# A change to a kernel

A Trainium2 kernel in raw Bass. Each change is traced through the code before it is run; then its result is given, and at the end why.

## The inputs

From the reference program:

~~~python
kernel_name = 'mk_vit_tower_d1_tok_img1024_r4_007efb'
~~~

The reference program's inputs, by name, type and shape:

~~~text
x: float32 [64, 3, 96, 96]
L0_tok_W: float32 [256, 768]
L0_tok_b: float32 [256]
L0_attn_g1: float32 [256]
L0_attn_b1: float32 [256]
L0_attn_Wa: float32 [256, 256]
L0_attn_ba: float32 [256]
L0_attn_Wb: float32 [256, 256]
L0_attn_bb: float32 [256]
L0_attn_Wc: float32 [256, 256]
L0_attn_bc: float32 [256]
L0_attn_g2: float32 [256]
L0_attn_b2: float32 [256]
L0_attn_W1: float32 [256, 1024]
L0_attn_bm1: float32 [1024]
L0_attn_W2: float32 [1024, 256]
L0_attn_bm2: float32 [256]
L0_ffn_w_q: float32 [256, 2048]
L0_ffn_bn_gamma: float32 [2048]
L0_ffn_bn_beta: float32 [2048]
L0_ffn_keys: float32 [8, 64, 2, 128]
L0_ffn_down_embed: float32 [4096, 256]
L0_ffn_up_embed: float32 [4096, 256]
~~~

## The kernel

This version passes the check below. Parts that the changes do not touch are left out, as marked.

~~~python
from contextlib import ExitStack
import numpy as np
import concourse.bass as bass
from concourse import mybir
ALU = mybir.AluOpType
ACT = mybir.ActivationFunctionType
AX_X = mybir.AxisListType.X
F32 = mybir.dt.float32
F16 = mybir.dt.float16
U32 = mybir.dt.uint32
P = 128
IMAGES, SEQ, DIM, PATCH = 64, 36, 256, 768
TOKENS = IMAGES * SEQ
TILES = TOKENS // P
HALVES = 2
BT = 3
BLK = BT * P
BPH = TILES // HALVES // BT
HT = BT * BPH
DC = DIM // P
KC = PATCH // P
HID = 1024
HC = HID // P
HEADS, NKEYS, TOPK = 8, 64, 8
PH = 2 * HEADS
QC = PH * P
PICKS = HEADS * TOPK
EA, EB = 128, 32
GB = 2
GT = GB * P
NBLK = TOKENS // GT
TURN_FIRST, TURN_AT = 11, 5
UP_FIRST = EB - 4
BQ = EB // 2
PAIRS = P // 2
PCH = PAIRS // 2
W_SCALE = 2.0 ** 15
EPS = 1e-5
STEPS = [("Y", 0), ("Y", 1), ("tG", 0), ("Y", 2), ("tG", 1), ("G", 0), ("tG", 2), ("G", 1), ("C", 0),
         ("G", 2), ("tM", 0), ("C", 1), ("Ma", 0), ("tM", 1), ("C", 2), ("Mb", 0), ("Ma", 1), ("tM", 2),
         ("Mb", 1), ("tF", 0), ("Ma", 2), ("S", 0), ("R", 0), ("Mb", 2), ("tF", 1), ("R", 1), ("tF", 2),
         ("R", 2)]
ROW_STEPS = [("Y", 0), ("Y", 1), ("Y", 2), ("G", 0), ("C", 0), ("G", 1), ("C", 1), ("G", 2), ("C", 2),
             ("M", 0), ("M", 1), ("M", 2)]
def numbered(*kinds):
    order = [s for s in STEPS if s[0] in kinds]
    return {s: n for n, s in enumerate(order)}, len(order)
ROW_USE, ROW_USES = numbered("Y", "Mb", "S")
COL_USE, COL_USES = numbered("tG", "tM", "tF", "C")
COLS_USE, COLS_USES = numbered("tG", "tM")
FREE_USE, FREES = numbered("tF", "C")
OUT_USE = {}
_n = 0
for _s in STEPS:
    if _s[0] in ("G", "Ma"):
        OUT_USE[_s] = _n
        _n += 3 * DC if _s[0] == "G" else HC
OUT_USES = _n
OB = 3
LOOP_CHAIN = 42
TOPK_LINKS, HOT_LINKS = 12, 4
assert OUT_USES % OB == 0
def vit_tower_kernel(nc, t):
    ctx = ExitStack()
    with ctx:
        def sem(name):
            return ctx.enter_context(nc.semaphore(name))
        def sb(name, shape, dt=F32):
            return ctx.enter_context(nc.sbuf_tensor(name, shape, dt))
        ps = ctx.enter_context(nc.psum_tensor("ps", [P, 8, 512], F32))
        down_w = sb("down_w", [P, DC, EB, EA])
        ident = sb("ident", [P, P])
        row_exp = sb("row_exp", [P, PICKS])
        neg_half = sb("neg_half", [P, PH])
        ARENA = 38144
        arena = sb("arena", [P, ARENA])
        at = [0]
        def carve(*shape, dt=F32):
            n = int(np.prod(shape)) // (2 if dt == F16 else 1)
            v = arena[:, at[0]:at[0] + n]
            at[0] += n
            assert at[0] <= ARENA, at[0]
            if dt != F32:
                v = v.bitcast(dt)
            if len(shape) == 2:
                v = v.rearrange("p (a b) -> p a b", a=shape[0])
            elif len(shape) == 3:
                v = v.rearrange("p (a b c) -> p a b c", a=shape[0], b=shape[1])
            elif len(shape) == 4:
                v = v.rearrange("p (a b c d) -> p a b c d", a=shape[0], b=shape[1], c=shape[2])
            return v
# ... lines 92 to 101 left out
        resid = carve(BPH, BT, DIM)
# ... lines 103 to 107 left out
        feat = carve(BPH, DC, BLK)
# ... lines 109 to 122 left out
        at[0] = 0
        up_w = carve(EB, DIM)
        iota_a = carve(EA, PCH, dt=F16)
        assert at[0] <= acts_at
        at[0] = acts_at
        acts = carve(2, EB, GT)
        hot_a = carve(2, EA, PCH, dt=F16)
        hot_b_hi = carve(2, 2 * EB, PCH, dt=F16)
        hot_b_lo = carve(2, 2 * EB, PCH, dt=F16)
        sims = carve(PH * NKEYS)
        pair_sums = carve(HEADS, TOPK * TOPK)
        out_row = carve(2, DIM)
        res_row = carve(2, DIM)
        picked = sims[:, :].rearrange("p (n j) -> p n j", j=TOPK)
        feat2 = sb("feat2", [P, 2, DC, GT])
        w_sim = sb("w_sim", [P, DC, PH * NKEYS])
# ... lines 139 to 150 left out
        mean_c = sb("mean_c", [P, DC])
# ... lines 152 to 155 left out
        q_scale = sb("q_scale", [P, PH])
        q_shift = sb("q_shift", [P, PH])
        q_tmp = sb("q_tmp", [P, PH])
        iota8 = sb("iota8", [P, TOPK])
        spare = sb("spare", [P, 1])
        zero_w = sb("zero_w", [P, P])
        iota_row = sb("iota_row", [P, EA], F16)
# ... lines 163 to 178 left out
        def row_slot(j):
            return ps[:, j // 2, (j % 2) * DIM:(j % 2) * DIM + DIM]
        def back_slot(j):
            return ps[:, 2 + j // 2, (j % 2) * DIM:(j % 2) * DIM + DIM]
        def col_slot(c):
            return ps[:, 2 + c, 0:BLK]
        def out_slot(n):
            return ps[:, 4 + n % OB, 0:BLK]
        moments = ps[:, 7, :]
        folded = ps[:, 2:6, :].rearrange("p a b -> p (a b)")
# ... lines 189 to 192 left out
        s_bar = sem("barrier_tables_in")
        s_tab = sem("down_table_in")
        s_up = sem("up_table_in")
        s_first_patch = [sem(f"first_patches_in{j}") for j in range(BT)]
        s_gatew = sem("gate_weights_in")
        s_mlpw = sem("mlp_weights_in")
        s_qw = sem("query_weights_in")
# ... lines 200 to 218 left out
        s_first = sem("first_column_ready")
# ... lines 220 to 226 left out
        s_bact = sem("barrier_act")
        s_qvf = sem("query_moment_free")
        s_f2 = [sem("features2_in0"), sem("features2_in1")]
        s_res = [sem("resid_in0"), sem("resid_in1")]
        s_sim = sem("sims_ready")
        s_simf = sem("sims_free")
        s_d = sem("down_ready")
        s_a = sem("acts_ready")
# ... lines 235 to 245 left out
        s_st = [sem("stored0"), sem("stored1")]
        block = ctx.enter_context(nc.Block())
        @block.sync
        def _(sp):
# ... lines 250 to 255 left out
            sp.dma_start(w_mlp1, t["w_mlp1"]).then_inc(s_mlpw, 16)
            sp.dma_start(w_mlp2, t["w_mlp2"]).then_inc(s_mlpw, 16)
            sp.dma_start(w_q, t["w_q"]).then_inc(s_qw, 16)
            sp.dma_start(down_w[:, :, :, :], t["down"]).then_inc(s_tab, 16)
            for k in range(BPH):
                sp.wait_ge(s_row, BT * (ROW_USE["Y", k] + 1))
                if k == 0:
# ... lines 263 to 282 left out
            for k in range(BPH):
                sp.wait_ge(s_sp2[k], 16 * (HALVES + 1))
                sp.wait_ge(s_sp1[k], 16 * (HALVES + 1))
            for r in range(2):
                sp.dma_start(res_row[:, r], t["resid"][:, r, :]).then_inc(s_res[r], 16)
            def block2(i, par, last):
                for r in range(2):
                    T = 2 * i + r
                    sp.wait_ge(s_of, T + 3)
                    sp.dma_start(t["out"][:, bass.ds(T, 1) if not isinstance(T, int) else slice(T, T + 1), :],
                                 out_row[:, r:r + 1, :]).then_inc(s_st[r], 16)
                    if not last:
                        sp.dma_start(res_row[:, r:r + 1, :],
                                     t["resid"][:, bass.ds(T + 2, 1) if not isinstance(T, int) else slice(T + 2, T + 3), :]) \
                            .then_inc(s_res[r], 16)
            def load2(i, par):
                sp.wait_ge(s_d, 16 * (i - 1))
                off = i * GT
                sp.dma_start(feat2[:, par], t["feat"][:, :, bass.ds(off, GT) if not isinstance(i, int) else slice(off, off + GT)]) \
                    .then_inc(s_f2[par], 16)
            for i in range(2):
                sp.wait_ge(s_sim, GB * (i + 1))
# ... lines 305 to 311 left out
            for i in range(NBLK - 3, NBLK):
                block2(i, i % 2, i == NBLK - 1)
            for r in range(2):
                sp.wait_ge(s_st[r], 16 + 16 * NBLK)
        @block.gpsimd
        def _(pool):
            chain = [0]
            def link(ins):
                chain[0] += 1
                ins.then_inc(s_pool, 1)
                pool.wait_ge(s_pool, chain[0])
            link(pool.memset(ident[:, :], 0.0))
            pool.affine_select(out=ident[:, :], in_=ident[:, :], compare_op=ALU.not_equal, fill=1.0,
                               base=0, pattern=[[-1, P]], channel_multiplier=1).then_inc(s_const, 1)
            pool.memset(row_exp[:, :], float(np.exp(1.0))).then_inc(s_const, 1)
            pool.memset(neg_half[:, :], -0.5).then_inc(s_const, 1)
            pool.iota(iota8[:, :], pattern=[[1, TOPK]], base=0, channel_multiplier=0,
                      allow_small_or_imprecise_dtypes=True).then_inc(s_const, 1)
            pool.iota(iota_row[:, :], pattern=[[1, EA]], base=0, channel_multiplier=0,
                      allow_small_or_imprecise_dtypes=True).then_inc(s_const, 1)
            pool.wait_ge(s_const, 5)
            def rstd_step(n):
                pool.wait_ge(s_var, n)
                pool.tensor_tensor(rstd[:, :], var_eps[:, :], neg_half[:, 0:BT], ALU.pow).then_inc(s_rstd, 1)
            with pool.Fori(0, HALVES) as hf:
                nv = [0]
                per_v = 4 * BPH
                def rstd_next():
                    nv[0] += 1
                    rstd_step(hf * per_v + nv[0])
                def centre(k):
                    pool.wait_ge(s_xn, hf * BPH + k + 1)
                    if k == 0:
                        pool.wait_ge(s_rowf, (hf * ROW_USES + ROW_USE["S", 0] + 2) * BT)
                    pool.tensor_tensor(centred[:, k], normed[:, k],
                                       shift.unsqueeze(1).to_broadcast([P, BT, DIM]), ALU.subtract) \
                        .then_inc(s_cen, 1)
                for kind, k in ROW_STEPS:
                    if kind == "Y":
                        rstd_next()
                        rstd_next()
                    elif kind == "C":
                        rstd_next()
                        pool.wait_ge(s_h2, hf * BPH + k + 1)
                        a = resid[:, k]
                        pool.tensor_tensor(a, a, embed[:, k], ALU.add).then_inc(s_pool, 1)
                        pool.wait_ge(s_pool, hf * BPH + k + 1 + chain[0])
                        pool.tensor_tensor(a, a, mlp_bias.unsqueeze(1).to_broadcast([P, BT, DIM]), ALU.add) \
                            .then_inc(s_base, 1)
                    elif kind == "M":
                        if k == 2:
                            centre(0)
                            centre(1)
                        rstd_next()
                centre(2)
                assert nv[0] == per_v
            pool.wait_ge(s_b, 4)
            pool.tensor_tensor(q_scale[:, :], q_vare[:, :], neg_half[:, :], ALU.pow).then_inc(s_bpool, 1)
            def exps_step(T):
                pool.wait_ge(s_ex, T + 1)
                pool.tensor_tensor(exps[:, :], row_exp[:, :], exps_in[:, :], ALU.pow).then_inc(s_e, 1)
            with pool.Fori(0, TILES) as T:
                exps_step(T)
        @block.scalar
        def _(act):
            loads = [("tok_b", tok_bias), ("pos", pos_row), ("mlp_b2", mlp_bias)]
            for name, dst in loads:
                act.dma_start(dst, t[name].to_broadcast([P, DIM])).then_inc(s_bp, 16)
            for name, dst in [("col_par", col_par[:, :, :]), ("gate_b", gate_bias[:, :, :]),
                              ("mlp_b1", hid_bias[:, :]), ("bn_par", bn_par[:, :, :])]:
# ... lines 382 to 386 left out
            with act.Fori(0, HALVES) as hf:
                for kind, k in STEPS:
# ... lines 389 to 404 left out
                    elif kind == "Ma":
                        for n in range(HC):
                            act.wait_ge(s_out, hf * OUT_USES + OUT_USE[kind, k] + n + 1)
                            nc.scalar.activation(hidden[:, n, :], out_slot(OUT_USE[kind, k] + n), ACT.Gelu,
                                                 bias=hid_bias[:, n:n + 1]).then_inc(s_outf, 1)
                    elif kind == "tF":
                        act.wait_ge(s_col, hf * COL_USES + COL_USE[kind, k] + 1)
                        act.wait_ge(s_sp2[k], hf * 16 + 16)
                        for c in range(DC):
                            ins = nc.scalar.activation(feat[:, k, c, :], col_slot(c), ACT.Copy,
                                                       accum_out=sums[:, c, bass.ds(hf * BPH + k, 1)])
                        ins.then_inc(s_colf, 1)
                        if k == 0:
                            act.wait_ge(s_colf, hf * FREES + FREE_USE[kind, k] + 2)
                            nc.scalar.activation(first_col[:, bass.ds(hf, 1), :],
                                                 feat[:, 0, :, 0:1].rearrange("p c o -> p o c"),
                                                 ACT.Copy).then_inc(s_first, 1)
                    elif kind == "S":
                        act.wait_ge(s_row, (hf * ROW_USES + ROW_USE[kind, 0] + 1) * BT)
                        nc.scalar.activation(shift, row_slot(0), ACT.Copy).then_inc(s_rowf, BT)
            def copy_turned(T):
                act.wait_ge(s_v, T + 1)
                for m in range(2):
                    p0 = m * PAIRS
                    ins = nc.scalar.activation(
                        turned[p0:p0 + PAIRS, :, :],
                        ps[p0:p0 + PAIRS, 6, 0:3 * P].rearrange("p (c n) -> p c n", c=3)[:, :, p0:p0 + PAIRS],
                        ACT.Copy)
                ins.then_inc(s_tv, 1)
            def gelus(i, par, first, end):
                for q in range(first, end):
                    act.wait_ge(s_d, 16 * i + q + 1)
                    nc.scalar.activation(acts[:, par, 2 * q:2 * q + 2, :],
                                         ps[:, q % 2, :].rearrange("p (b n) -> p b n", b=2),
                                         ACT.Gelu_apprx_tanh).then_inc(s_a, 1)
            act.wait_ge(s_cen, HALVES * BPH)
            gelus(0, 0, 0, BQ)
            act.wait_ge(s_bpe, 2)
            nc.scalar.activation(w_sim[:, :, :].rearrange("p c n -> p (c n)"), folded, ACT.Copy).then_inc(s_bact, 1)
            for k in range(BPH):
                act.wait_ge(s_sp1[k], 16 * (HALVES + 1))
                act.wait_ge(s_sp2[k], 16 * (HALVES + 1))
            gelus(1, 1, 0, TURN_FIRST)
            copy_turned(0)
            gelus(1, 1, TURN_FIRST, BQ)
            copy_turned(1)
            gelus(2, 0, 0, TURN_AT)
            copy_turned(2)
            gelus(2, 0, TURN_AT, BQ // 2)
            def full_block(i, par, more):
                copy_turned(2 * i + 1)
                gelus(i + 1, 1 - par, BQ // 2, BQ // 2 + TURN_AT)
                copy_turned(2 * i + 2)
                gelus(i + 1, 1 - par, BQ // 2 + TURN_AT, BQ)
                if more:
                    gelus(i + 2, par, 0, BQ // 2)
            with act.Fori(1, NBLK - 2, 2) as i:
                for n in range(2):
                    full_block(i + n, 1 - n, True)
            full_block(NBLK - 2, 1, False)
            copy_turned(TILES - 1)
        @block.tensor
        def _(pe):
# ... lines 468 to 476 left out
                def cols_free(step):
                    order = [x for x in STEPS if x in COL_USE]
                    before = order[order.index(step) - 1]
                    if before in COLS_USE:
                        pe.wait_ge(s_colsb, hf * COLS_USES + COLS_USE[before] + 1)
                    elif step == order[0]:
                        pe.wait_ge(s_colf, hf * FREES + 1)
                    else:
                        pe.wait_ge(s_colf, hf * FREES + FREE_USE[before] + 2)
                def turn(src, kind, k, ready):
                    pe.wait_ge(ready, hf * BPH + k + 1)
                    cols_free((kind, k))
                    for c in range(DC):
                        for j in range(BT):
                            ins = nc.tensor.transpose(col_slot(c)[:, j * P:(j + 1) * P],
                                                      src[:, k, j, c * P:(c + 1) * P], ident[:, :])
                    ins.then_inc(s_col, 1)
                def rows_free(kind, k, j):
                    pe.wait_ge(s_rowf, (hf * ROW_USES + ROW_USE[kind, k]) * BT + max(j + 1, 2))
# ... lines 496 to 561 left out
            def down(i, par, first, end):
                for q in range(first, end):
                    pe.wait_ge(s_a, 16 * i + q + 1)
                    for b in range(2):
                        for c in range(DC):
                            ins = nc.tensor.matmul(ps[:, q % 2, b * GT:(b + 1) * GT], down_w[:, c, 2 * q + b, :],
                                                   feat2[:, par, c, :], start=(c == 0), stop=(c == DC - 1))
                    ins.then_inc(s_d, 1)
            pe.sem_inc(s_a, 2)
            pe.wait_ge(s_tab, 16)
            pe.wait_ge(s_rowf, (HALVES * ROW_USES + 1) * BT)
            pe.wait_ge(s_b, 2)
            for c in range(DC):
                ins = nc.tensor.matmul(back_slot(0)[:, c * P:(c + 1) * P], delta[:, c:c + 1].to_broadcast([P, P]),
                                       ident[:, :], start=True, stop=True)
            ins.then_inc(s_bpe, 1)
            pe.wait_ge(s_f2[0], 16)
            down(0, 0, 0, 4)
            pe.wait_ge(s_qw, 16)
            pe.wait_ge(s_b, 3)
            for h in range(PH):
# ... lines 583 to 585 left out
                    ins = nc.tensor.matmul(ps[:, 4 + h % OB, 0:DIM + 1], w_q[:, c, h * P:(h + 1) * P],
                                           cov[:, c, :], start=(c == 0), stop=(c == DC - 1))
                ins.then_inc(s_mom, 1)
            down(0, 0, 4, BQ)
            pe.wait_ge(s_b, 6)
            pe.wait_ge(s_bar, 32)
            for c in range(DC):
# ... lines 593 to 608 left out
            def sim(i, par, tiles):
                for r in tiles:
                    pe.wait_ge(s_simf, 2 * i + r + 1)
                    for n in range(2):
                        for c in range(DC):
                            ins = nc.tensor.matmul(ps[:, 4 + n, :], feat2[:, par, c, r * P:(r + 1) * P],
                                                   w_sim[:, c, n * 512:(n + 1) * 512],
                                                   start=(c == 0), stop=(c == DC - 1))
                    ins.then_inc(s_sim, 1)
            def turn_picks(i, r):
                pe.wait_ge(s_pk, 2 * i + r + 1)
                pe.wait_ge(s_vf, 2 * i + r + 1)
                for m in range(3):
                    ins = nc.tensor.transpose(ps[:, 6, m * P:(m + 1) * P],
                                              picks[:, r, m, :, :].rearrange("p a b -> p (a b)"), ident[:, :])
                ins.then_inc(s_v, 1)
            def spread(i, r, between=None):
                for ch in range(PAIRS // 8):
                    if ch % 4 == 0:
                        pe.wait_ge(s_oh, (2 * i + r) * 2 + ch // 4 + 1)
                    pe.wait_ge(s_gf, (2 * i + r) * 8 + ch + 1)
                    for p in range(8):
                        tt = (ch % 4) * 8 + p
                        o = ps[:, 2 + ch % 2, p * 2 * EB:(p + 1) * 2 * EB]
                        nc.tensor.matmul(o, hot_a[:, ch // 4, :, tt], hot_b_hi[:, ch // 4, :, tt],
                                         start=True, stop=False)
                        ins = nc.tensor.matmul(o, hot_a[:, ch // 4, :, tt], hot_b_lo[:, ch // 4, :, tt],
                                               start=False, stop=True)
                    ins.then_inc(s_g, 1)
                    if between and ch % 2:
                        up(*between, UP_FIRST + ch // 2, UP_FIRST + ch // 2 + 1)
            def up(i, par, r, first, end):
                if first == 0:
                    pe.wait_ge(s_gf, (2 * i + r) * 8 + 8 + 2)
                    pe.wait_ge(s_of, 2 * i + r + 2)
                for b in range(first, end):
                    ins = nc.tensor.matmul(ps[:, 7, r * DIM:(r + 1) * DIM], acts[:, par, b, r * P:(r + 1) * P],
                                           up_w[:, b, :], start=(b == 0), stop=(b == EB - 1))
                if end == EB:
                    ins.then_inc(s_o, 1)
            sim(0, 0, [0])
            pe.wait_ge(s_f2[1], 16)
            down(1, 1, 0, 1)
            sim(0, 0, [1])
            down(1, 1, 1, TURN_FIRST)
# ... lines 654 to 660 left out
            sim(1, 1, [0])
            up(0, 0, 1, 0, UP_FIRST)
            sim(1, 1, [1])
            pe.wait_ge(s_f2[0], 32)
            down(2, 0, 0, TURN_AT)
            turn_picks(1, 0)
            down(2, 0, TURN_AT, BQ // 2)
            def full_block(i, par, loads):
                other = 1 - par
                spread(i, 0, (i - 1, other, 1))
                turn_picks(i, 1)
                up(i, par, 0, 0, UP_FIRST)
                spread(i, 1, (i, par, 0))
                sim(i + 1, other, [0])
                up(i, par, 1, 0, UP_FIRST)
                sim(i + 1, other, [1])
                down(i + 1, other, BQ // 2, BQ // 2 + TURN_AT)
                turn_picks(i + 1, 0)
                down(i + 1, other, BQ // 2 + TURN_AT, BQ)
                if loads is not None:
                    pe.wait_ge(s_f2[par], loads)
                    down(i + 2, par, 0, BQ // 2)
            with pe.Fori(1, NBLK - 2, 2) as i:
                for n in range(2):
                    full_block(i + n, 1 - n, i * 8 + (24 if n == 0 else 40))
            full_block(NBLK - 2, 1, None)
            last = NBLK - 1
            spread(last, 0, (last - 1, 1, 1))
            turn_picks(last, 1)
# ... lines 690 to 693 left out
        def _(dve):
            V = nc.vector
            V.memset(zero_w[:, :], 0.0).then_inc(s_dve, 1)
            def take_wait():
                return V.memset(spare[:, :], 0.0)
            for k in range(BPH):
                dve.sem_inc(s_sp1[k], 16)
            for r in range(2):
                dve.sem_inc(s_st[r], 16)
            dve.wait_ge(s_bp, 48)
            V.tensor_tensor(tok_bias, tok_bias, pos_row, ALU.add).then_inc(s_b, 1)
            dve.wait_ge(s_b, 1)
            with dve.Fori(0, HALVES) as hf:
                n_chain = [0]
                n_var = [0]
                def link(ins):
                    n_chain[0] += 1
                    ins.then_inc(s_dve, 1)
                    dve.wait_ge(s_dve, hf * LOOP_CHAIN + 1 + n_chain[0])
                def norm(src, dst, done):
                    for j in range(BT):
                        ins = V.bn_stats(stats[:, j, :], src[:, j, :])
                    link(ins)
                    take_wait()
                    for j in range(BT):
                        ins = V.bn_aggr(mv[:, j, :], stats[:, j, :])
                    link(ins)
                    V.tensor_scalar(var_eps[:, :], mv[:, :, 1], EPS, None, ALU.add).then_inc(s_var, 1)
                    n_var[0] += 1
                    dve.wait_ge(s_rstd, hf * (4 * BPH) + n_var[0])
                    for j in range(BT):
                        ins = V.tensor_scalar(dst[:, j, :], src[:, j, :], mv[:, j, 0:1], rstd[:, j:j + 1],
                                              ALU.subtract, ALU.mult)
                    if done is None:
                        link(ins)
                    else:
                        ins.then_inc(done, 1)
                for kind, k in ROW_STEPS:
# ... lines 732 to 764 left out
                        dve.wait_ge(s_colf, hf * FREES + FREE_USE[kind, k] + 2)
                        norm(resid[:, k], normed[:, k], s_h2)
                    elif kind == "M":
                        dve.wait_ge(s_base, hf * BPH + k + 1)
                        for j in range(BT):
                            dve.wait_ge(s_row, (hf * ROW_USES + ROW_USE["Mb", k]) * BT + max(j + 1, 2))
                            V.tensor_tensor(embed[:, k, j, :], row_slot(j), resid[:, k, j, :], ALU.add) \
                                .then_inc(s_rowf, 1)
# ... lines 773 to 776 left out
            done = [1 + HALVES * LOOP_CHAIN]
            def link(ins):
                done[0] += 1
                ins.then_inc(s_dve, 1)
                dve.wait_ge(s_dve, done[0])
            dve.wait_ge(s_colf, HALVES * FREES + 1)
            link(V.tensor_reduce(mean_c[:, :], sums[:, :, :], AX_X, ALU.add))
            link(V.tensor_scalar(mean_c[:, :], mean_c[:, :], 1.0 / TOKENS, None, ALU.mult))
            V.tensor_tensor(delta[:, :], mean_c[:, :], first_col[:, 0, :], ALU.subtract).then_inc(s_b, 1)
            dve.wait_ge(s_b, 2)
            dve.wait_ge(s_bpe, 1)
            dve.wait_ge(s_mom, HALVES * BPH)
            for c in range(DC):
                ins = V.tensor_scalar(outer[:, c, :], back_slot(0), delta[:, c:c + 1], None, ALU.mult)
            link(ins)
            link(V.tensor_copy(cov[:, :, DIM], mean_c[:, :]))
            V.scalar_tensor_tensor(out=cov[:, :, 0:DIM], in0=moments.rearrange("p (c n) -> p c n", c=DC),
                                   scalar=1.0 / TOKENS, in1=outer, op0=ALU.mult, op1=ALU.subtract) \
                .then_inc(s_b, 1)
            dve.wait_ge(s_bar, 32)
            dve.wait_ge(s_par, 16 * 4)
            for h in range(PH):
                dve.wait_ge(s_mom, HALVES * BPH + h + 1)
                if h:
                    dve.wait_ge(s_qvf, h)
# ... lines 802 to 859 left out
            def experts(r, lk):
                key_x, key_y = keys_xy[:, 0, :], keys_xy[:, 1, :]
                lk(V.tensor_scalar(upper[:, :], key_y, float(EB), None, ALU.is_ge))
                V.scalar_tensor_tensor(out=picks[:, r, 0, :, :],
                                       in0=key_x.unsqueeze(1).to_broadcast([P, 2, PICKS]), scalar=2.0,
                                       in1=upper[:, :].unsqueeze(1).to_broadcast([P, 2, PICKS]),
                                       op0=ALU.mult, op1=ALU.add)
                lk(V.scalar_tensor_tensor(out=picks[:, r, 1, 0, :], in0=upper[:, :], scalar=-float(EB),
                                          in1=key_y, op0=ALU.mult, op1=ALU.add))
                V.tensor_scalar(picks[:, r, 1, 1, :], picks[:, r, 1, 0, :], float(EB), None, ALU.add)
            def weights(T, r, lk):
                dve.wait_ge(s_e, T + 1)
                e3 = exps[:, :].rearrange("p (h k) -> p h k", h=HEADS)
                lk(V.tensor_reduce(norm_z[:, :], e3, AX_X, ALU.add))
                lk(V.reciprocal(inv_z[:, :], norm_z[:, :]))
                for m in range(2):
                    ins = V.scalar_tensor_tensor(out=picks[:, r, 2, m, :].rearrange("p (h k) -> p h k", h=HEADS),
                                                 in0=e3, scalar=W_SCALE,
                                                 in1=inv_z[:, :].unsqueeze(2).to_broadcast([P, HEADS, TOPK]),
                                                 op0=ALU.mult, op1=ALU.mult)
                ins.then_inc(s_pk, 1)
# ... lines 881 to 898 left out
            def products(i, par, r):
                dve.wait_ge(s_a, 16 * i + 16 + 2)
                for ch in range(PAIRS // 8):
                    dve.wait_ge(s_g, (2 * i + r) * 8 + ch + 1)
                    a = acts[:, par, :, r * P:(r + 1) * P].rearrange("p b (m t) -> p m b t", m=2)[
                        :, :, :, ch * 8:(ch + 1) * 8]
                    g = ps[:, 2 + ch % 2, :].rearrange("p (t m b) -> p m b t", m=2, b=EB)
                    V.tensor_tensor(a, a, g, ALU.mult).then_inc(s_gf, 1)
            def final(i, r):
                T = 2 * i + r
                dve.wait_ge(s_o, T + 1)
                dve.wait_ge(s_res[r], 16 * i + 16)
                dve.wait_ge(s_st[r], 16 * i + 16)
                V.scalar_tensor_tensor(out=out_row[:, r, :], in0=ps[:, 7, r * DIM:(r + 1) * DIM],
                                       scalar=1.0 / W_SCALE, in1=res_row[:, r, :], op0=ALU.mult,
                                       op1=ALU.add).then_inc(s_of, 1)
            def linker(first):
                n = [0]
                def lk(ins):
                    n[0] += 1
                    ins.then_inc(s_dve, 1)
                    dve.wait_ge(s_dve, first + n[0])
                return lk, n
            lk, n = linker(start_chain)
            def choices(i, par, lk):
                top_keys(2 * i + 2, lk)
                top_pairs(lk)
                experts(0, lk)
                top_keys(2 * i + 3, lk)
                weights(2 * i + 2, 0, lk)
                top_pairs(lk)
                experts(1, lk)
                hots(2 * i + 2, lk)
                weights(2 * i + 3, 1, lk)
# ... lines 933 to 947 left out
            def full_block(i, par, lk):
                products(i, par, 0)
                final(i - 1, 1)
                hots(2 * i + 1, lk)
                products(i, par, 1)
                final(i, 0)
                choices(i, par, lk)
# ... lines 955 to 970 left out
def kernel(x, L0_tok_W, L0_tok_b, L0_attn_g1, L0_attn_b1, L0_attn_Wa, L0_attn_ba, L0_attn_Wb, L0_attn_bb,
# ... lines 972 to 975 left out
    def rows(w):
        w = np.asarray(w)
        return w.reshape(-1, P, w.shape[1]).transpose(1, 0, 2)
    def columns(v):
        return np.asarray(v).reshape(-1, P).T
# ... lines 981 to 987 left out
    arrays = {
# ... lines 989 to 1000 left out
        "w_q_t": rows(w_q.T),
        "bn_par": np.stack([columns(L0_ffn_bn_gamma), columns(L0_ffn_bn_beta)], axis=1),
        "keys_t": np.asarray(L0_ffn_keys).transpose(3, 2, 0, 1).reshape(P, PH, NKEYS),
        "down": np.asarray(L0_ffn_down_embed).T.reshape(DC, P, EA, EB).transpose(1, 0, 3, 2),
        "up": np.asarray(L0_ffn_up_embed).reshape(EA, EB, DIM),
    }
    arrays = {"in_" + k: np.ascontiguousarray(v) for k, v in arrays.items()}
    nc = bacc.Bacc("TRN2", target_bir_lowering=False, num_devices=1)
    t = {k[3:]: nc.dram_tensor(k, v.shape, mybir.dt.from_np(v.dtype), kind="ExternalInput").ap()
         for k, v in arrays.items()}
    t["resid"] = nc.dram_tensor("resid_dram", (P, TILES, DIM), F32, kind="Internal").ap()
    t["feat"] = nc.dram_tensor("feat_dram", (P, DC, TOKENS), F32, kind="Internal").ap()
    out = nc.dram_tensor("out", (TOKENS, DIM), F32, kind="ExternalOutput").ap()
# ... lines 1014 to 1018 left out
~~~

## The check

Each version is built for the chip and then run in the instruction-level simulator with its race detector on. The run must end, and the outputs must be finite and agree with the reference within bounds. A version can fail by a data race, a semaphore race, a deadlock, NaN or inf, wrong values, a read of memory that it has not written, or a refusal by the build. The simulator fills memory that was never written with NaN and refuses most reads of bytes that still belong to an earlier tile.

## Change 1, to the kernel above

~~~diff
--- before.py
+++ after.py
@@ -34,8 +34,10 @@
 BQ = EB // 2
 PAIRS = P // 2
 PCH = PAIRS // 2
+X_SCALE = 2.0 ** 11
 W_SCALE = 2.0 ** 15
 EPS = 1e-5
+EXPONENT = 0x7F800000
 STEPS = [("Y", 0), ("Y", 1), ("tG", 0), ("Y", 2), ("tG", 1), ("G", 0), ("tG", 2), ("G", 1), ("C", 0),
          ("G", 2), ("tM", 0), ("C", 1), ("Ma", 0), ("tM", 1), ("C", 2), ("Mb", 0), ("Ma", 1), ("tM", 2),
          ("Mb", 1), ("tF", 0), ("Ma", 2), ("S", 0), ("R", 0), ("Mb", 2), ("tF", 1), ("R", 1), ("tF", 2),
@@ -49,6 +51,7 @@
 COL_USE, COL_USES = numbered("tG", "tM", "tF", "C")
 COLS_USE, COLS_USES = numbered("tG", "tM")
 FREE_USE, FREES = numbered("tF", "C")
+PART_PRODUCTS = [(w, x, c) for c in range(DC) for w, x in ((0, 0), (0, 1), (1, 0))]
 OUT_USE = {}
 _n = 0
 for _s in STEPS:
@@ -68,11 +71,13 @@
         def sb(name, shape, dt=F32):
             return ctx.enter_context(nc.sbuf_tensor(name, shape, dt))
         ps = ctx.enter_context(nc.psum_tensor("ps", [P, 8, 512], F32))
-        down_w = sb("down_w", [P, DC, EB, EA])
+        down_w = sb("down_w", [P, EB + 1, DC * EA])
+        down_parts = down_w[:, :, :].rearrange("p b n -> p (b n)").bitcast(F16) \
+            .rearrange("p (b h n) -> p b h n", b=EB + 1, h=2)
         ident = sb("ident", [P, P])
         row_exp = sb("row_exp", [P, PICKS])
         neg_half = sb("neg_half", [P, PH])
-        ARENA = 38144
+        ARENA = 37888
         arena = sb("arena", [P, ARENA])
         at = [0]
         def carve(*shape, dt=F32):
@@ -123,6 +128,8 @@
         at[0] = 0
         up_w = carve(EB, DIM)
         iota_a = carve(EA, PCH, dt=F16)
+        feat_parts = [carve(2, DC * GT, dt=F16)]
+        res_row = [carve(DIM)]
         assert at[0] <= acts_at
         at[0] = acts_at
         acts = carve(2, EB, GT)
@@ -131,8 +138,8 @@
         hot_b_lo = carve(2, 2 * EB, PCH, dt=F16)
         sims = carve(PH * NKEYS)
         pair_sums = carve(HEADS, TOPK * TOPK)
-        out_row = carve(2, DIM)
-        res_row = carve(2, DIM)
+        feat_parts.append(carve(2, DC * GT, dt=F16))
+        res_row.append(carve(DIM))
         picked = sims[:, :].rearrange("p (n j) -> p n j", j=TOPK)
         feat2 = sb("feat2", [P, 2, DC, GT])
         w_sim = sb("w_sim", [P, DC, PH * NKEYS])
@@ -156,6 +163,13 @@
         q_scale = sb("q_scale", [P, PH])
         q_shift = sb("q_shift", [P, PH])
         q_tmp = sb("q_tmp", [P, PH])
+        table_max = sb("table_max", [P, HALVES])
+        row_max = sb("row_max", [P, 1])
+        all_max = sb("all_max", [P, 1])
+        power = sb("power", [P, 1], U32)
+        inverse = sb("inverse", [P, 1], U32)
+        table_scale = sb("table_scale", [P, 1])
+        act_scale = sb("act_scale", [P, 1])
         iota8 = sb("iota8", [P, TOPK])
         spare = sb("spare", [P, 1])
         zero_w = sb("zero_w", [P, P])
@@ -193,6 +207,11 @@
         s_bar = sem("barrier_tables_in")
         s_tab = sem("down_table_in")
         s_up = sem("up_table_in")
+        s_scale = sem("table_scale_ready")
+        s_thi = sem("table_first_parts_ready")
+        s_split = sem("table_parts_ready")
+        s_fhi = sem("feature_first_parts_ready")
+        s_fsplit = sem("feature_parts_ready")
         s_first_patch = [sem(f"first_patches_in{j}") for j in range(BT)]
         s_gatew = sem("gate_weights_in")
         s_mlpw = sem("mlp_weights_in")
@@ -256,7 +275,7 @@
             sp.dma_start(w_mlp1, t["w_mlp1"]).then_inc(s_mlpw, 16)
             sp.dma_start(w_mlp2, t["w_mlp2"]).then_inc(s_mlpw, 16)
             sp.dma_start(w_q, t["w_q"]).then_inc(s_qw, 16)
-            sp.dma_start(down_w[:, :, :, :], t["down"]).then_inc(s_tab, 16)
+            sp.dma_start(down_w[:, 1:EB + 1, :], t["down"]).then_inc(s_tab, 16)
             for k in range(BPH):
                 sp.wait_ge(s_row, BT * (ROW_USE["Y", k] + 1))
                 if k == 0:
@@ -284,15 +303,16 @@
                 sp.wait_ge(s_sp2[k], 16 * (HALVES + 1))
                 sp.wait_ge(s_sp1[k], 16 * (HALVES + 1))
             for r in range(2):
-                sp.dma_start(res_row[:, r], t["resid"][:, r, :]).then_inc(s_res[r], 16)
+                sp.dma_start(res_row[r], t["resid"][:, r, :]).then_inc(s_res[r], 16)
             def block2(i, par, last):
                 for r in range(2):
                     T = 2 * i + r
                     sp.wait_ge(s_of, T + 3)
                     sp.dma_start(t["out"][:, bass.ds(T, 1) if not isinstance(T, int) else slice(T, T + 1), :],
-                                 out_row[:, r:r + 1, :]).then_inc(s_st[r], 16)
+                                 res_row[r].unsqueeze(1)).then_inc(s_st[r], 16)
                     if not last:
-                        sp.dma_start(res_row[:, r:r + 1, :],
+                        sp.wait_ge(s_st[r], 16 * i + 16)
+                        sp.dma_start(res_row[r].unsqueeze(1),
                                      t["resid"][:, bass.ds(T + 2, 1) if not isinstance(T, int) else slice(T + 2, T + 3), :]) \
                             .then_inc(s_res[r], 16)
             def load2(i, par):
@@ -312,7 +332,7 @@
             for i in range(NBLK - 3, NBLK):
                 block2(i, i % 2, i == NBLK - 1)
             for r in range(2):
-                sp.wait_ge(s_st[r], 16 + 16 * NBLK)
+                sp.wait_ge(s_st[r], 16 * NBLK)
         @block.gpsimd
         def _(pool):
             chain = [0]
@@ -365,13 +385,46 @@
                         rstd_next()
                 centre(2)
                 assert nv[0] == per_v
+            def split_table(q):
+                pool.wait_ge(s_d, q + 1)
+                for n in range(2):
+                    b = q * 2 + n
+                    src = down_w[:, bass.ds(b + 1, 1), :]
+                    hi = down_parts[:, bass.ds(b, 1), 0, :]
+                    pool.tensor_scalar(hi, src, table_scale[:, 0:1], None, ALU.mult).then_inc(s_thi, 1)
+                    pool.wait_ge(s_thi, b + 1)
+                    pool.scalar_tensor_tensor(out=down_parts[:, bass.ds(b, 1), 1, :], in0=src,
+                                              scalar=table_scale[:, 0:1], in1=hi,
+                                              op0=ALU.mult, op1=ALU.subtract).then_inc(s_split, 1)
+            pool.wait_ge(s_scale, 1)
+            with pool.Fori(0, 4) as q:
+                split_table(q)
             pool.wait_ge(s_b, 4)
             pool.tensor_tensor(q_scale[:, :], q_vare[:, :], neg_half[:, :], ALU.pow).then_inc(s_bpool, 1)
+            with pool.Fori(4, BQ) as q:
+                split_table(q)
             def exps_step(T):
                 pool.wait_ge(s_ex, T + 1)
                 pool.tensor_tensor(exps[:, :], row_exp[:, :], exps_in[:, :], ALU.pow).then_inc(s_e, 1)
-            with pool.Fori(0, TILES) as T:
-                exps_step(T)
+            def split_features(i, par):
+                pool.wait_ge(s_fhi, i)
+                pool.scalar_tensor_tensor(out=feat_parts[par][:, 1, :],
+                                          in0=feat2[:, par].rearrange("p c n -> p (c n)"), scalar=X_SCALE,
+                                          in1=feat_parts[par][:, 0, :], op0=ALU.mult, op1=ALU.subtract) \
+                    .then_inc(s_fsplit, 1)
+            split_features(1, 1)
+            exps_step(0)
+            exps_step(1)
+            split_features(2, 0)
+            exps_step(2)
+            exps_step(3)
+            with pool.Fori(1, NBLK - 2, 2) as i:
+                for n in range(2):
+                    split_features(i + n + 2, 1 - n)
+                    exps_step(2 * (i + n) + 2)
+                    exps_step(2 * (i + n) + 3)
+            exps_step(TILES - 2)
+            exps_step(TILES - 1)
         @block.scalar
         def _(act):
             loads = [("tok_b", tok_bias), ("pos", pos_row), ("mlp_b2", mlp_bias)]
@@ -431,37 +484,48 @@
                         ps[p0:p0 + PAIRS, 6, 0:3 * P].rearrange("p (c n) -> p c n", c=3)[:, :, p0:p0 + PAIRS],
                         ACT.Copy)
                 ins.then_inc(s_tv, 1)
-            def gelus(i, par, first, end):
+            def split_features(i, par, loads):
+                act.wait_ge(s_f2[par], loads)
+                nc.scalar.activation(feat_parts[par][:, 0, :], feat2[:, par].rearrange("p c n -> p (c n)"),
+                                     ACT.Copy, scale=X_SCALE).then_inc(s_fhi, 1)
+            def gelus(i, par, first, end, scale=None):
                 for q in range(first, end):
                     act.wait_ge(s_d, 16 * i + q + 1)
                     nc.scalar.activation(acts[:, par, 2 * q:2 * q + 2, :],
                                          ps[:, q % 2, :].rearrange("p (b n) -> p b n", b=2),
-                                         ACT.Gelu_apprx_tanh).then_inc(s_a, 1)
+                                         ACT.Gelu_apprx_tanh,
+                                         scale=1.0 if scale is None else scale).then_inc(s_a, 1)
             act.wait_ge(s_cen, HALVES * BPH)
             gelus(0, 0, 0, BQ)
+            act.wait_ge(s_scale, 1)
             act.wait_ge(s_bpe, 2)
             nc.scalar.activation(w_sim[:, :, :].rearrange("p c n -> p (c n)"), folded, ACT.Copy).then_inc(s_bact, 1)
             for k in range(BPH):
                 act.wait_ge(s_sp1[k], 16 * (HALVES + 1))
                 act.wait_ge(s_sp2[k], 16 * (HALVES + 1))
-            gelus(1, 1, 0, TURN_FIRST)
+            split_features(1, 1, 16)
+            back = act_scale[:, 0:1]
+            gelus(1, 1, 0, TURN_FIRST, back)
             copy_turned(0)
-            gelus(1, 1, TURN_FIRST, BQ)
+            gelus(1, 1, TURN_FIRST, BQ, back)
+            split_features(2, 0, 32)
             copy_turned(1)
-            gelus(2, 0, 0, TURN_AT)
+            gelus(2, 0, 0, TURN_AT, back)
             copy_turned(2)
-            gelus(2, 0, TURN_AT, BQ // 2)
-            def full_block(i, par, more):
+            gelus(2, 0, TURN_AT, BQ // 2, back)
+            def full_block(i, par, loads):
                 copy_turned(2 * i + 1)
-                gelus(i + 1, 1 - par, BQ // 2, BQ // 2 + TURN_AT)
+                if loads is not None:
+                    split_features(i + 2, par, loads)
+                gelus(i + 1, 1 - par, BQ // 2, BQ // 2 + TURN_AT, back)
                 copy_turned(2 * i + 2)
-                gelus(i + 1, 1 - par, BQ // 2 + TURN_AT, BQ)
-                if more:
-                    gelus(i + 2, par, 0, BQ // 2)
+                gelus(i + 1, 1 - par, BQ // 2 + TURN_AT, BQ, back)
+                if loads is not None:
+                    gelus(i + 2, par, 0, BQ // 2, back)
             with act.Fori(1, NBLK - 2, 2) as i:
                 for n in range(2):
-                    full_block(i + n, 1 - n, True)
-            full_block(NBLK - 2, 1, False)
+                    full_block(i + n, 1 - n, i * 8 + (24 if n == 0 else 40))
+            full_block(NBLK - 2, 1, None)
             copy_turned(TILES - 1)
         @block.tensor
         def _(pe):
@@ -563,9 +627,20 @@
                 for q in range(first, end):
                     pe.wait_ge(s_a, 16 * i + q + 1)
                     for b in range(2):
+                        for n, (w, x, c) in enumerate(PART_PRODUCTS):
+                            ins = nc.tensor.matmul(ps[:, q % 2, b * GT:(b + 1) * GT],
+                                                   down_parts[:, 2 * q + b, w, c * EA:(c + 1) * EA],
+                                                   feat_parts[par][:, x, c * GT:(c + 1) * GT],
+                                                   start=(n == 0), stop=(n == len(PART_PRODUCTS) - 1))
+                    ins.then_inc(s_d, 1)
+            def first_down(first, end):
+                for q in range(first, end):
+                    pe.wait_ge(s_a, q + 1)
+                    for b in range(2):
                         for c in range(DC):
-                            ins = nc.tensor.matmul(ps[:, q % 2, b * GT:(b + 1) * GT], down_w[:, c, 2 * q + b, :],
-                                                   feat2[:, par, c, :], start=(c == 0), stop=(c == DC - 1))
+                            ins = nc.tensor.matmul(ps[:, q % 2, b * GT:(b + 1) * GT],
+                                                   down_w[:, 1 + 2 * q + b, c * EA:(c + 1) * EA],
+                                                   feat2[:, 0, c, :], start=(c == 0), stop=(c == DC - 1))
                     ins.then_inc(s_d, 1)
             pe.sem_inc(s_a, 2)
             pe.wait_ge(s_tab, 16)
@@ -574,9 +649,11 @@
             for c in range(DC):
                 ins = nc.tensor.matmul(back_slot(0)[:, c * P:(c + 1) * P], delta[:, c:c + 1].to_broadcast([P, P]),
                                        ident[:, :], start=True, stop=True)
+            ins = nc.tensor.matmul(back_slot(1)[:, 0:P], row_max[:, 0:1].to_broadcast([P, P]), ident[:, :],
+                                   start=True, stop=True)
             ins.then_inc(s_bpe, 1)
             pe.wait_ge(s_f2[0], 16)
-            down(0, 0, 0, 4)
+            first_down(0, 4)
             pe.wait_ge(s_qw, 16)
             pe.wait_ge(s_b, 3)
             for h in range(PH):
@@ -586,7 +663,7 @@
                     ins = nc.tensor.matmul(ps[:, 4 + h % OB, 0:DIM + 1], w_q[:, c, h * P:(h + 1) * P],
                                            cov[:, c, :], start=(c == 0), stop=(c == DC - 1))
                 ins.then_inc(s_mom, 1)
-            down(0, 0, 4, BQ)
+            first_down(4, BQ)
             pe.wait_ge(s_b, 6)
             pe.wait_ge(s_bar, 32)
             for c in range(DC):
@@ -647,7 +724,8 @@
                 if end == EB:
                     ins.then_inc(s_o, 1)
             sim(0, 0, [0])
-            pe.wait_ge(s_f2[1], 16)
+            pe.wait_ge(s_split, EB)
+            pe.wait_ge(s_fsplit, 1)
             down(1, 1, 0, 1)
             sim(0, 0, [1])
             down(1, 1, 1, TURN_FIRST)
@@ -661,11 +739,11 @@
             sim(1, 1, [0])
             up(0, 0, 1, 0, UP_FIRST)
             sim(1, 1, [1])
-            pe.wait_ge(s_f2[0], 32)
+            pe.wait_ge(s_fsplit, 2)
             down(2, 0, 0, TURN_AT)
             turn_picks(1, 0)
             down(2, 0, TURN_AT, BQ // 2)
-            def full_block(i, par, loads):
+            def full_block(i, par, more):
                 other = 1 - par
                 spread(i, 0, (i - 1, other, 1))
                 turn_picks(i, 1)
@@ -677,13 +755,13 @@
                 down(i + 1, other, BQ // 2, BQ // 2 + TURN_AT)
                 turn_picks(i + 1, 0)
                 down(i + 1, other, BQ // 2 + TURN_AT, BQ)
-                if loads is not None:
-                    pe.wait_ge(s_f2[par], loads)
+                if more:
+                    pe.wait_ge(s_fsplit, i + 2)
                     down(i + 2, par, 0, BQ // 2)
             with pe.Fori(1, NBLK - 2, 2) as i:
                 for n in range(2):
-                    full_block(i + n, 1 - n, i * 8 + (24 if n == 0 else 40))
-            full_block(NBLK - 2, 1, None)
+                    full_block(i + n, 1 - n, True)
+            full_block(NBLK - 2, 1, False)
             last = NBLK - 1
             spread(last, 0, (last - 1, 1, 1))
             turn_picks(last, 1)
@@ -698,8 +776,6 @@
                 return V.memset(spare[:, :], 0.0)
             for k in range(BPH):
                 dve.sem_inc(s_sp1[k], 16)
-            for r in range(2):
-                dve.sem_inc(s_st[r], 16)
             dve.wait_ge(s_bp, 48)
             V.tensor_tensor(tok_bias, tok_bias, pos_row, ALU.add).then_inc(s_b, 1)
             dve.wait_ge(s_b, 1)
@@ -765,6 +841,12 @@
                         dve.wait_ge(s_colf, hf * FREES + FREE_USE[kind, k] + 2)
                         norm(resid[:, k], normed[:, k], s_h2)
                     elif kind == "M":
+                        if k == 2:
+                            dve.wait_ge(s_tab, 16)
+                            V.tensor_reduce(table_max[:, bass.ds(hf, 1)],
+                                            down_w[:, bass.ds(hf * (EB // HALVES) + 1, EB // HALVES), :]
+                                            .rearrange("p b n -> p (b n)"), AX_X, ALU.max,
+                                            apply_absolute_value=True)
                         dve.wait_ge(s_base, hf * BPH + k + 1)
                         for j in range(BT):
                             dve.wait_ge(s_row, (hf * ROW_USES + ROW_USE["Mb", k]) * BT + max(j + 1, 2))
@@ -779,6 +861,7 @@
                 done[0] += 1
                 ins.then_inc(s_dve, 1)
                 dve.wait_ge(s_dve, done[0])
+            link(V.tensor_reduce(row_max[:, :], table_max[:, :], AX_X, ALU.max))
             dve.wait_ge(s_colf, HALVES * FREES + 1)
             link(V.tensor_reduce(mean_c[:, :], sums[:, :, :], AX_X, ALU.add))
             link(V.tensor_scalar(mean_c[:, :], mean_c[:, :], 1.0 / TOKENS, None, ALU.mult))
@@ -793,6 +876,13 @@
             V.scalar_tensor_tensor(out=cov[:, :, 0:DIM], in0=moments.rearrange("p (c n) -> p c n", c=DC),
                                    scalar=1.0 / TOKENS, in1=outer, op0=ALU.mult, op1=ALU.subtract) \
                 .then_inc(s_b, 1)
+            link(V.tensor_reduce(all_max[:, :], back_slot(1)[:, 0:P], AX_X, ALU.max))
+            link(V.tensor_scalar(all_max[:, :], all_max[:, :], 2.0 ** -100, None, ALU.max))
+            link(V.tensor_scalar(power[:, :], all_max[:, :].bitcast(U32), EXPONENT, None, ALU.bitwise_and))
+            link(V.tensor_scalar(inverse[:, :], power[:, :], EXPONENT, None, ALU.bitwise_xor))
+            link(V.tensor_scalar(table_scale[:, :], inverse[:, :].bitcast(F32), 2.0 ** 13, None, ALU.mult))
+            V.tensor_scalar(act_scale[:, :], power[:, :].bitcast(F32), 2.0 ** -14 / X_SCALE, None, ALU.mult) \
+                .then_inc(s_scale, 1)
             dve.wait_ge(s_bar, 32)
             dve.wait_ge(s_par, 16 * 4)
             for h in range(PH):
@@ -908,9 +998,8 @@
                 T = 2 * i + r
                 dve.wait_ge(s_o, T + 1)
                 dve.wait_ge(s_res[r], 16 * i + 16)
-                dve.wait_ge(s_st[r], 16 * i + 16)
-                V.scalar_tensor_tensor(out=out_row[:, r, :], in0=ps[:, 7, r * DIM:(r + 1) * DIM],
-                                       scalar=1.0 / W_SCALE, in1=res_row[:, r, :], op0=ALU.mult,
+                V.scalar_tensor_tensor(out=res_row[r], in0=ps[:, 7, r * DIM:(r + 1) * DIM],
+                                       scalar=1.0 / W_SCALE, in1=res_row[r], op0=ALU.mult,
                                        op1=ALU.add).then_inc(s_of, 1)
             def linker(first):
                 n = [0]
@@ -1001,7 +1090,8 @@
         "w_q_t": rows(w_q.T),
         "bn_par": np.stack([columns(L0_ffn_bn_gamma), columns(L0_ffn_bn_beta)], axis=1),
         "keys_t": np.asarray(L0_ffn_keys).transpose(3, 2, 0, 1).reshape(P, PH, NKEYS),
-        "down": np.asarray(L0_ffn_down_embed).T.reshape(DC, P, EA, EB).transpose(1, 0, 3, 2),
+        "down": np.asarray(L0_ffn_down_embed).T.reshape(DC, P, EA, EB).transpose(1, 3, 0, 2)
+                .reshape(P, EB, DC * EA),
         "up": np.asarray(L0_ffn_up_embed).reshape(EA, EB, DIM),
     }
     arrays = {"in_" + k: np.ascontiguousarray(v) for k, v in arrays.items()}
~~~

### Trace

1. The hunks in order.
- Constants: X_SCALE 2^11, EXPONENT, and PART_PRODUCTS with 6 triples.
- `down_w` becomes [P, 33, 256], with the f16 view `down_parts` [P, 33, 2, 256]. ARENA becomes 37888.
- `feat_parts[0]` and `res_row[0]` lie after `iota_a`. `feat_parts[1]` and `res_row[1]` replace `out_row` and `res_row` at the tail.
- Seven small tiles and five semaphores are added.
- SP: the table DMA goes to slots 1..32, stores leave from `res_row`, a wait on s_st is added, and the last wait is 16*NBLK.
- Pool: `split_table`, `split_features`, and a reordered exps loop.
- ACT: `split_features`, and a scale on the gelus.
- PE: six-product `down`, `first_down`, a row_max matmul into bank 2, and waits on s_split and s_fsplit.
- DVE: table_max, the scale chain, in-place `final`, and the s_st seeds removed.
- Host: the layout of "down".

2. Space. `down_w` grows by 256 words and the arena shrinks by 256. The small tiles hold 8 words, so growth is small. Arena tail: 16384+4096+2048+2048+1024+512+512+256 = 26880, and 37888-26880 = 11008. Head: 8192+2048+512+256 = 11008. Both asserts hold only if `acts_at` is 11008. The old sum, 27136+11008 = 38144, matches the old ARENA. `carve(DIM)` has one dimension and stays [P,256].

3. Table slots. Fp32 block b sits in slot b+1, and its parts go to slot b. For q=0, Pool waits s_d >= 1, so first_down(0) has read slots 1 and 2. Block 0 writes slot 0 and block 1 writes slot 1. For q=7, slots 14 and 15 are written while PE may read slot 17 and up. For q=15, slots 30 and 31 are written from 31 and 32. Does block 1's hi overwrite slot 1 while block 0's second instruction reads it? Both run on Pool. The Trainium skill's GPSIMD page says each core takes its own 16 partitions and starts the next instruction after finishing its share, so this read-then-write stays in order per core. The read of hi after its write has `pool.wait_ge(s_thi, b + 1)`, which is 1, 2, ..., 32.

4. Does DVE's maximum read the table too early or too late? `dve.wait_ge(s_tab, 16)` precedes it. The slices are 1..16 and 17..32, so slot 0 is never read. The second half's result is followed by linked DVE instructions of the norms in that M step, and those links wait on later DVE completions before `row_max`. Pool writes only after s_scale, which comes later on DVE.

5. Scale arithmetic. With exponent field E, power is 2^(E-127). The xor gives field 255-E, which is 2^(128-E). Times 2^13, table_scale = 2^(141-E) = 2^(14-e), where e = E-127. The largest entry is below 2^(e+1), hence below 2^15 after scaling, and fits f16. act_scale = 2^e * 2^-14 * 2^-11, exactly the inverse of table_scale times X_SCALE. The floor 2^-100 avoids field 0. Features are normalised over 256 values, at most about 16 before the shift, and 2^11 leaves room to about 32. The three products per c drop only lo*lo. Every RAW pair in the chain is linked, and act_scale carries s_scale.

6. Bank 2. The row_max matmul writes columns 256..383, giving row_max[n] on every partition. Its start clears bits beside finished groups, not data. DVE reads it after s_bpe >= 1. PE returns to bank 2 for `folded` only after s_b >= 6, which DVE raises later. The moment matmuls use banks 4..6 and first_down uses 0..1, so no bank is shared at that time.

7. Feature parts. Block 1: ACT waits s_f2[1] >= 16 and Pool waits s_fhi >= 1. PE waits s_fsplit >= 1 and s_split >= 32. Block 2: 32. Loop i=1: block 3 with 8+24 = 32, block 4 with 8+40 = 48. i=3: block 5 with 48. i=5: block 8 with 80, its fifth load. Pool covers 1, 2, 3..8, and exps cover 0..3, 4..15, 16, 17. Does ACT overwrite parts still being read by down(i)? Its gelus(i) up to BQ waited for s_d = 16*(i+1) already. Does load2(i+2) overwrite feat2 while Pool reads it? It waits s_d >= 16*(i+1), and down(i) itself waited for s_fsplit >= i.

8. Deadlock by the earlier s_f2 wait in ACT? At split(i+2), PE has passed turn_picks(i,1), hence spread(i,0), up(i-1,1) and all of down(i). DVE can finish final(i-1,1), so SP can pass block2(i-1) and load. A load that sat behind block2(i) would already have blocked the old PE wait, because up(i,1) ends in spread(i+1,0). Pool: split(3) follows exps 3, and copy_turned(3) needs only picks 3. exps 4 comes after split(3), which does not need it. At the start, split_table(0..3) needs s_d 4, issued before PE waits s_b 3; the remaining splits follow q_scale. No cycle.

9. Output rows. `final` reads and writes `res_row[r]` at the same addresses. SP stores after s_of >= T+3, then waits s_st[r] >= 16*i+16 (16 at i=0, 80 at i=4) before the reload. DVE waits s_res[r] >= 16*i+16. The last total is 16*9 = 144. With the seeds gone, each count has one meaning.

10. Aliasing with the first phase. `feat_parts` is written by ACT after s_bpe >= 2 and the spill waits, so PE's earlier reads are over. `res_row[1]` lies inside the old `res_row` area, loaded at the same point as before. `res_row[0]`, words 10752..11007, is loaded by SP after the spill waits. Which first-phase buffer held it stands in left-out lines, as does the value of `start_chain`; neither is guessed.

11. Legality. Pool operands are SBUF only. The f16 matmul operands are both f16 and sum into fp32 PSUM. The ACT scale is [P,1] fp32. DVE's bit operations are U32 to U32. Host transpose (1,3,0,2) yields [P, EB, DC, EA], which matches c*EA.

12. Weighing. No printed line shows a fault. The riskiest new access is Pool's in-place split of `down_w` beneath PE, closed by `pool.wait_ge(s_d, q + 1)` with the one-slot offset. The hidden neighbour of `res_row[0]` is the remaining doubt, as a race. The forecast is a pass.

Verdict before the run: it passes the check (chance of passing: 82 in 100).

### Result

The version was refused by the build.

~~~text
ValueError: I-439: Engine Pool is invalid for TensorScalarPtr instruction. Must be DVE. A scalar_tensor_tensor runs only on the Vector engine (DVE), and the compiler refuses the program. Use nc.vector.scalar_tensor_tensor
  line 1105, in kernel: vit_tower_kernel(nc, t)
  line 336, in vit_tower_kernel: @block.gpsimd
  line 401, in _: split_table(q)
  line 396, in split_table: pool.scalar_tensor_tensor(out=down_parts[:, bass.ds(b, 1), 1, :], in0=src,
~~~

## Trying a fix

The message refuses `pool.scalar_tensor_tensor` at line 396 in `split_table`: that form runs only on DVE, and the call stands in the `@block.gpsimd` program. Change 1 added it; step 11 checked operands and dtypes but not the engine. The `pool.tensor_scalar` just above it got past this point. `split_features` on Pool has the same call, not yet reached. A repair has to supply `src * scale - hi` from Pool's `tensor_scalar` and `tensor_tensor`. In the table, the source can be scaled in place once `hi` is made: nothing else needs it. `feat2` must stay unscaled for `sim`, so each 256-word half is scaled into slot 32 of `down_w`, free after block 31. Keeping the work on Pool leaves every other engine's order and counts alone.

~~~diff
--- before.py
+++ after.py
@@ -393,8 +393,9 @@
                     hi = down_parts[:, bass.ds(b, 1), 0, :]
                     pool.tensor_scalar(hi, src, table_scale[:, 0:1], None, ALU.mult).then_inc(s_thi, 1)
-                    pool.wait_ge(s_thi, b + 1)
-                    pool.scalar_tensor_tensor(out=down_parts[:, bass.ds(b, 1), 1, :], in0=src,
-                                              scalar=table_scale[:, 0:1], in1=hi,
-                                              op0=ALU.mult, op1=ALU.subtract).then_inc(s_split, 1)
+                    pool.wait_ge(s_thi, b * 2 + 1)
+                    pool.tensor_scalar(src, src, table_scale[:, 0:1], None, ALU.mult).then_inc(s_thi, 1)
+                    pool.wait_ge(s_thi, b * 2 + 2)
+                    pool.tensor_tensor(down_parts[:, bass.ds(b, 1), 1, :], src, hi, ALU.subtract) \
+                        .then_inc(s_split, 1)
             pool.wait_ge(s_scale, 1)
             with pool.Fori(0, 4) as q:
@@ -409,8 +410,11 @@
             def split_features(i, par):
                 pool.wait_ge(s_fhi, i)
-                pool.scalar_tensor_tensor(out=feat_parts[par][:, 1, :],
-                                          in0=feat2[:, par].rearrange("p c n -> p (c n)"), scalar=X_SCALE,
-                                          in1=feat_parts[par][:, 0, :], op0=ALU.mult, op1=ALU.subtract) \
-                    .then_inc(s_fsplit, 1)
+                scaled = down_w[:, EB, :]
+                for c in range(DC):
+                    pool.tensor_scalar(scaled, feat2[:, par, c, :], X_SCALE, None, ALU.mult).then_inc(s_thi, 1)
+                    pool.wait_ge(s_thi, (i - 1) * 3 + (2 * EB + 2 * c + 1))
+                    pool.tensor_tensor(feat_parts[par][:, 1, c * GT:(c + 1) * GT], scaled,
+                                       feat_parts[par][:, 0, c * GT:(c + 1) * GT], ALU.subtract) \
+                        .then_inc(s_fsplit if c == DC - 1 else s_thi, 1)
             split_features(1, 1)
             exps_step(0)
~~~

No `scalar_tensor_tensor` remains in the printed Pool code. The table raises `s_thi` to 64; each feature block adds three, and its last wait counts the first half's subtraction, so `s_fsplit` still means both halves. Scaling by powers of two keeps the values, and no space is added. The risks are the reuse of slot 32 without a wait, where a write follows a read on the same Pool partitions, and a second fault hidden behind the refusal. A pass is likely. Chance of passing: 77 in 100.

The patched version failed with a data race.

~~~text
RaceCondition: Single-core race (core 0)
WRITE(down_w) without proper synchronization with prior op READ(down_w) which is Pool instruction #56, but this WRITE is only synchronized with Pool instructions through #55.
Prior Instruction I-441 :  PL TensorTensor out=[dt.float16@down_w_set:R[Pool_tmp_446][[16896, 128], [1, 256]]] in=[dt.float32@down_w_set:R[Pool_tmp_430][[8448, 128], [1, 256]], dt.float16@down_w_set:R[Pool_tmp_421][[16896, 128], [1, 256]]] op=AluOpType.subtract  update:S[table_parts_ready]++1
[cut]
~~~

### A second try, on top of the first

The refusal is gone; a race that it hid now shows. The first patch kept the order without a wait that step 3 had held safe. Pool instruction #56 is the `subtract` raising `table_parts_ready`; it reads the source of block b in slot b+1. The cut message does not name the writer. By the printed order it is the next block's `hi`, which goes to slot b+1 and waits for `s_thi` only, so through the in-place scaling, #55. The reader's own count, `s_split`, is waited for nowhere on Pool. The repair has to wait for `s_split` after each block. The same slip stands in the patched `split_features`: each scaling overwrites slot 32, which the previous `subtract` read. Each half there needs a wait too, on `s_thi` or `s_fsplit`.

~~~diff
--- before.py
+++ after.py
@@ -398,4 +398,5 @@
                     pool.tensor_tensor(down_parts[:, bass.ds(b, 1), 1, :], src, hi, ALU.subtract) \
                         .then_inc(s_split, 1)
+                    pool.wait_ge(s_split, b + 1)
             pool.wait_ge(s_scale, 1)
             with pool.Fori(0, 4) as q:
@@ -417,4 +418,8 @@
                                        feat_parts[par][:, 0, c * GT:(c + 1) * GT], ALU.subtract) \
                         .then_inc(s_fsplit if c == DC - 1 else s_thi, 1)
+                    if c == DC - 1:
+                        pool.wait_ge(s_fsplit, i)
+                    else:
+                        pool.wait_ge(s_thi, (i - 1) * 3 + (2 * EB + 2 * c + 2))
             split_features(1, 1)
             exps_step(0)
~~~

Each `subtract` has now completed before Pool writes its source slot or the scratch again. The counts are b + 1 for the table, and for block i the second of its three `s_thi` increments, then i on `s_fsplit`. Every new wait is for an instruction that Pool issued just before it, so no cycle can form. The remaining risk is another fault later in the run, in code not yet reached, such as the early use of the words under `res_row[0]`. Chance of passing: 77 in 100.

The patched version passed the check.

The pass confirms that neither the refusal nor the race remains for the check; nothing was run on a chip. The patch cures the fault and keeps the table and feature splits. The new waits answer the race detector; no message shows that a chip needs them. No run tested the `split_features` waits alone.

Two sentences of the tries are too strong. "A repair has to supply" the difference from Pool's own instructions is not so: the first message itself names `nc.vector.scalar_tensor_tensor`, so moving the work to DVE was another way past the refusal. "Each half there needs a wait too" holds for the first half only. Before slot 32 is written for block i + 1, Pool waits for `s_fhi` to reach i + 1. ACT raises that count after a wait on `s_d` that only `down(i)` can satisfy, and PE starts `down(i)` after `s_fsplit` has reached i. The second half's `pool.wait_ge(s_fsplit, i)` therefore adds no order that the next block lacked.

## Why change 1 failed

The first message gives the deciding rule: a `scalar_tensor_tensor` belongs to the Vector engine alone. Before change 1 no printed Pool line issued one, and `down` read the fp32 table directly, so Pool had nothing to split. The passing run shows that this build accepts Pool's `tensor_scalar` with the `table_scale` operand.

The second message gives another rule: the race detector does not take Pool's program order as ordering a write after an earlier instruction's read of the same bytes; Pool needs an explicit drain between the two, or a wait that can pass only after that read is done, on the reader's own count or on one ordered after it.

On a chip. The build refuses this version, so no program exists and nothing reaches a chip.

The trace in hindsight. Step 11 went wrong. It closed Pool's legality with "Pool operands are SBUF only", which checks the memory and not whether the engine has the instruction. In the printed kernel Pool issues `memset`, `affine_select`, `iota` and `tensor_tensor`, while every `scalar_tensor_tensor` stands on `V`. That made both Pool calls new uses needing proof.

Step 3 treated only the ordering of the table's call, and rested the write after a read on each core's own order. That argument does not satisfy the check: the patched version needed a wait on `s_split` or an explicit drain after each block. Step 12's "closed by `pool.wait_ge(s_d, q + 1)` with the one-slot offset" holds between Pool and PE, but that wait does not order Pool after its own read. Its "No printed line shows a fault" is false, since both Pool calls are printed.

Step 10 is right that `res_row[1]` lies inside the old `res_row` area. With `acts_at` at 11008, that area spanned words 37632 to 38143, and the new row fills 37632 to 37887. What the step left unsaid is that `feat_parts[1]`, words 37120 to 37631, covers the old `out_row`.

To carry over. When a change gives Pool an instruction that the passing kernel issued only on the Vector engine, check the instruction kind against the engine as well as the operands' memory. A `scalar_tensor_tensor` on Pool is refused by the build. Where Pool overwrites bytes that its own earlier instruction read, give the check a wait that can pass only after that read is done; a count that another engine raises later in the same chain serves as well as the reader's own.
